# A change to a kernel

A Trainium2 kernel in raw Bass. Each change is traced through the code before it is run; then its result is given, and at the end why.

## The inputs

From the reference program:

~~~python
kernel_name = 'mk_audio_tower_d1_tok_audfeat512_r4_ed8c6d'
~~~

The reference program's inputs, by name, type and shape:

~~~text
x: float32 [64, 375, 128]
L0_tok_W_in: float32 [4, 128, 128]
L0_tok_b_in: float32 [4, 128]
L0_tok_W_out: float32 [4, 128, 128]
L0_tok_b_out: float32 [4, 128]
L0_tok_core_diag: float32 [5, 128]
L0_attn_Q: float32 [8, 128, 128]
L0_attn_V: float32 [8, 128, 16]
L0_ffn_gate_w: float32 [8, 128]
L0_ffn_w1: float32 [8, 512, 128]
L0_ffn_w2: float32 [8, 128, 512]
L0_ffn_w3: float32 [8, 512, 128]
L0_ffn_sw1: float32 [512, 128]
L0_ffn_sw2: float32 [128, 512]
~~~

## The kernel

This version passes the check below. Parts that the changes do not touch are left out, as marked.

~~~python
from contextlib import ExitStack
import concourse.bass as bass
from concourse import mybir
F32 = mybir.dt.float32
BF16 = mybir.dt.bfloat16
I32 = mybir.dt.int32
U32 = mybir.dt.uint32
ALU = mybir.AluOpType
ACT = mybir.ActivationFunctionType
AX = mybir.AxisListType
D = 128
BATCH = 64
FRAMES = 374
TOK = FRAMES // 2
PAIRS = BATCH // 2
HALF = 192
COLS = 2 * HALF
RT = COLS // 128
M1 = TOK - 128
# ... lines 20 to 26 stand in the diff
INNER = 512
# ... lines 28 to 34 stand in the diff
EPS = 1e-5
FIRST_FULL, LAST_FULL = 4, PAIRS - 4
BANKED = 4
LISTED = 8
SHARED_UP = ((PAIRS, 0), (PAIRS, 4), (PAIRS, 6), (PAIRS, 8), (PAIRS, 11), (PAIRS + 1, 2))
SHARED_DOWN = ((PAIRS, 4), (PAIRS, 7), (PAIRS, 9), (PAIRS + 1, 1), (PAIRS + 1, 5))
# ... lines 41 to 47 stand in the diff
def wait_apart(eng, sem, count, met):
    if not isinstance(count, int):
        count = eng.to_reg(count)
        eng.wait_ge(met, 1)
    wait(eng, sem, count)
def iterations(eng, step):
    for it in range(-2, FIRST_FULL):
# ... lines 55 to 59 left out
    for it in range(FIRST_FULL + 2 * turns, PAIRS + 2):
        step(it, it % 2)
def tiles(eng, step, ready=None):
    for t in range(LISTED):
        step(t, t, 0)
    if ready:
        ready()
    with eng.Fori(1, TILES // LISTED - 1) as turn:
        for n in range(LISTED):
            step(turn * LISTED + n, n, turn)
    for t in range((TILES // LISTED - 1) * LISTED, TILES):
        step(t, t % LISTED, t // LISTED)
def has(tile):
    return not isinstance(tile, int) or 0 <= tile < TILES
def runs(pair):
    return not isinstance(pair, int) or 0 <= pair < PAIRS
def tower(nc, xT, w_in, b_in, w_out, b_out, core, q_w, v_w, gate_w, w1, w3, w2, sw1, sw2, out):
    ctx = ExitStack()
    with ctx:
        def sb(name, shape, dt=F32):
            return ctx.enter_context(nc.sbuf_tensor(name, shape, dt))
        def sem(name):
            return ctx.enter_context(nc.semaphore(name))
# ... lines 83 to 95 left out
        sw1_sb = sb("sw1_sb", [128, INNER])
        sw2_sb = sb("sw2_sb", [128, INNER])
        ident = sb("ident", [128, 128])
        before = sb("before", [128, 128], BF16)
# ... lines 100 to 102 left out
        valid_hi = sb("valid_hi", [128, RT])
        valid = sb("valid", [128, RT])
        pad_far = sb("pad_far", [128, RT])
        xin = sb("xin", [128, 2, FRAMES])
        x_sq = sb("x_sq", [128, 2, FRAMES])
        xl = [sb(f"xl{i}", [128, 2, FRAMES]) for i in range(LAYERS)]
        sq = [sb(f"sq{i}", [128, 2, FRAMES]) for i in range(LAYERS)]
        z = [sb(f"z{i}", [128, 2, FRAMES]) for i in range(LAYERS + 1)]
        z_sum = sb("z_sum", [128, 2, FRAMES])
        pooled = sb("pooled", [128, COLS])
# ... lines 113 to 119 left out
        xnT = [sb(f"xnT{i}", [128, COLS]) for i in range(2)]
        QX = HEADS * COLS
# ... lines 122 to 125 left out
        prob = [wide[:, 2 * QX:2 * QX + 3 * COLS].rearrange("p (r n) -> p r n", r=3),
# ... lines 127 to 143 stand in the diff
        top_f = sb("top_f", [128, RT])
        is_top = sb("is_top", [128, RT, E])
        chosen = sb("chosen", [128, RT, E], BF16)
        place = sb("place", [128, RT, E])
# ... lines 148 to 157 stand in the diff
        zero8 = sb("zero8", [1, E])
        list_start = sb("list_start", [1, E])
        count = sb("count", [1, E])
# ... lines 161 to 163 left out
        past_n = sb("past_n", [1, TILES, E])
        t_exp = sb("t_exp", [1, TILES])
# ... lines 166 to 182 stand in the diff
        pT0_ps, pT1_ps, pv_ps, d_ps = bank
        mix_ps, b_ps = side_ps[:, 0:512], side_ps[:, 512:1024]
        up_ps = (pT0_ps, pT1_ps, score_ps[:, 0:512], score_ps[:, 512:1024])
        y_ps = (d_ps, b_ps)
# ... lines 187 to 200 stand in the diff
            return a * 16 + u - (1 if isinstance(a, int) and a < 2 and u > 0 else 0)
        def last_pair(c):
            return isinstance(c, int) and c == PAIRS - 1
        def scores_in(c, n):
            ps = side_ps if last_pair(c) and n % 4 >= 2 else score_ps
            at = 512 * (n % 2)
            return ps[:, at:at + 2 * TOK].rearrange("p (t n) -> p t n", t=2)
        def scores_free(c, n):
# ... lines 209 to 240 stand in the diff
        def _(sp):
            sp.dma_start(w_in_sb[:, :, :], w_in).then_inc(s["mixer_weights"], 16)
            sp.dma_start(xin[:, :, :], xT[:, 0:2 * FRAMES].rearrange("p (a n) -> p a n", a=2)).then_inc(s["xin_loaded"], 16)
# ... lines 244 to 246 left out
            sp.dma_start(w2_sb[:, :], w2).then_inc(s["expert_weights"], 16)
# ... lines 248 to 270 stand in the diff
                if runs(a) and (not isinstance(nxt, int) or nxt < PAIRS):
                    wait(sp, s["mix_mm"], a * 16 + 2)
                    wait(sp, s["x_squared"], a * 2 + 2)
# ... lines 274 to 294 stand in the diff
                    sp.wait_ge(s["z0_act"], PAIRS * 2)
# ... lines 296 to 303 left out
            sp.wait_ge(s["pT_tr"], PAIRS * STEPS)
            for k in range(PAIRS):
                if 2 <= k < PAIRS - XS:
                    load_xs(k + XS)
                if k < 2 * E:
# ... lines 309 to 337 stand in the diff
                    allow_small_or_imprecise_dtypes=True)
# ... lines 339 to 342 left out
            gp.iota(tile_no[:, :], pattern=[[1, TILES]], base=0, channel_multiplier=0,
                    allow_small_or_imprecise_dtypes=True).then_inc(s["gp_const"], 1)
            gp.wait_ge(s["gp_const"], 5)
            gp.affine_select(out=ident[:, :], in_=ident[:, :], compare_op=ALU.not_equal, fill=1.0,
                             base=0, pattern=[[-1, 128]], channel_multiplier=1).then_inc(s["gp_const"], 1)
            gp.affine_select(out=before[:, :], in_=before[:, :], compare_op=ALU.is_gt, fill=0.0,
# ... lines 349 to 357 stand in the diff
            def step(it, par):
                a, b, d, e = it + 2, it + 1, it - 1, it - 2
                for n in range(STEPS):
# ... lines 361 to 381 left out
                    if runs(a) and n in (5, 8, 9, 11):
                        k = (5, 8, 9, 11).index(n)
                        for h in range(2):
# ... lines 385 to 393 left out
                            right = z[0] if k == 2 else z[i + 1]
# ... lines 395 to 441 stand in the diff
            act.dma_start(core_sb[:, :], core).then_inc(s["core_loaded"], 16)
# ... lines 443 to 458 left out
            def step(it, par):
                a, b, c, d = it + 2, it + 1, it, it - 1
                for n in range(STEPS):
# ... lines 462 to 480 left out
                    if n == 6 and runs(b):
                        wait(act, s["xn_tr"], b + 1)
                        act.activation(xnT[1 - par][:, :], b_ps[:, 0:COLS], ACT.Copy).then_inc(s["xnT_ok"], 1)
                    if runs(c):
                        if m == 0:
                            wait(act, s["pT_tr"], (c * 4 + hp - 1) * 3)
# ... lines 487 to 493 stand in the diff
                        mixer_tanh(a, 4 * hp + 1 + m)
# ... lines 495 to 499 left out
                    if n == 10 and runs(b):
                        wait(act, s["h_out"], b + 1)
                        wait(act, s["h2_ok"], (b - 1) * 2)
                        act.activation(h_res[1 - par][:, :, :], h_raw[:, :, :], ACT.Copy).then_inc(s["h_kept"], 1)
            iterations(act, step)
            for k in range(PAIRS):
                if k >= 2:
# ... lines 507 to 515 stand in the diff
                if has(t):
# ... lines 517 to 534 left out
            xgT_copy(0, 0)
# ... lines 536 to 542 stand in the diff
        def _(dve):
            dve.memset(ones[:, :], 1.0)
            dve.memset(minus_half[:, :], -0.5)
            dve.memset(zero8[:, :], 0.0)
            dve.memset(pooled[:, :], 0.0)
            for p in range(2):
                dve.memset(xv[p][:, :, :, 0:HD], 0.0)
# ... lines 550 to 556 stand in the diff
# ... lines 557 to 560 left out
            for i in range(LAYERS):
# ... lines 562 to 574 stand in the diff
                for t in range(RT):
                    wait_apart(dve, s[stat], n * RT + t + 1, s["gp_const"])
                    dve.bn_aggr(mv[:, t, :], st[:, t, :]).then_inc(s[mean], 1)
            def merge(pair, g, p):
# ... lines 579 to 581 left out
                wait(dve, s["rden_ok"], pair * 2 + g + 1)
                dve.tensor_tensor(attn[:, :, :], tr[:, :, 0:HD],
                                  rden[:, :].rearrange("p (n o) -> p n o", o=1).to_broadcast([128, RT * 4, HD]),
                                  ALU.mult).then_inc(s["attn_ok"], 1)
# ... lines 586 to 593 stand in the diff
            def pool(b, h):
                wait(dve, s["z_added"], b * 8 + 6 + h + 1)
# ... lines 596 to 602 stand in the diff
                src = b_ps[:, 0:COLS].rearrange("p (b n) -> p b n", b=2)
                dve.tensor_copy(qx[p][:, j // 2, :, HALF * (j % 2):HALF * (j % 2) + HALF], src).then_inc(s["qx_ok"], 1)
# ... lines 605 to 610 left out
            def choose(e):
# ... lines 612 to 618 left out
                dve.tensor_copy(top_f[:, :], top_i[:, :, 0]).then_inc(s["topf_ok"], 1)
# ... lines 620 to 625 left out
                dve.tensor_tensor(chosen[:, :, :], is_top[:, :, :],
                                  valid[:, :].rearrange("p (t o) -> p t o", o=1).to_broadcast([128, RT, E]),
                                  ALU.mult).then_inc(s["chosen_ok"], 1)
            def place_rows(e):
                wait(dve, s["rank_mm"], e + 1)
                rank = d_ps[:, 0:RT * E].rearrange("p (t e) -> p t e", t=RT)
                wait(dve, s["next_ok"], e)
                dve.tensor_tensor(place[:, :, :], rank,
                                  next_place[:, :].rearrange("p (o e) -> p o e", o=1).to_broadcast([128, RT, E]),
                                  ALU.add).then_inc(s["place_ok"], 1)
                wait(dve, s["place_ok"], e + 1)
                dve.tensor_tensor(next_place[:, :], next_place[:, :], d_ps[:, RT * E:RT * E + E],
                                  ALU.add).then_inc(s["next_ok"], 1)
                dve.tensor_tensor(place_of[:, :, :], place[:, :, :], chosen[:, :, :], ALU.mult)\
                   .then_inc(s["placeof_ok"], 1)
                wait(dve, s["placeof_ok"], e + 1)
                dve.tensor_reduce(place_f[:, :], place_of[:, :, :], AX.X, ALU.add).then_inc(s["placef_ok"], 1)
                wait(dve, s["placef_ok"], e + 1)
# ... lines 644 to 649 stand in the diff
                dve.tensor_copy(xv[p][:, :, :, 0:HD], heads[:, 0::2, :, :])
                for half in range(2):
                    x = dve.tensor_copy(xv_tail[p][64 * half:64 * half + 64, half, :, 0:HD],
                                        heads[64 * half:64 * half + 64, 1, :, :])
# ... lines 654 to 665 stand in the diff
                    hp, m = divmod(n, 3)
# ... lines 667 to 699 left out
                    if n == 4 and runs(b):
                        wait(dve, s["rstd1_ok"], b + 1)
                        for t in range(RT):
                            dve.tensor_scalar(xn[:, t, :], h_raw[:, t, :], mv1[:, t, 0:1], rstd1[:, t:t + 1],
                                              ALU.subtract, ALU.mult).then_inc(s["xn_ok"], 1)
                    if n == 5 and runs(e):
                        place_rows(e)
                    if n >= 6 and runs(b):
                        qx_copy(b, n - 6 + (n > 9), 1 - par)
                    if n == 7 and runs(d):
# ... lines 710 to 721 stand in the diff
# ... lines 722 to 727 left out
                        dve.tensor_copy(xn2T[:, :], d_ps[:, 0:COLS]).then_inc(s["xn2T_ok"], 1)
            iterations(dve, step)
            n = 0
            def done(ins):
                nonlocal n
                n += 1
# ... lines 734 to 739 stand in the diff
            done(dve.tensor_copy(ntile[:, :], ntile_i[:, :]))
            done(dve.tensor_tensor_scan(ends[:, :], ntile[:, :], zero8[:, :], 0.0, ALU.add, ALU.add))
            for lo, hi in ((0, LISTED), (LISTED, TILES)):
# ... lines 743 to 750 left out
                done(dve.tensor_reduce(t_exp[:, part], past[:, part, :], AX.X, ALU.add))
# ... lines 752 to 759 stand in the diff
            for k in range(len(ADDED) + 1, PAIRS - 1):
                add_shared(k)
            dve.wait_ge(s["up_weights"], 32 * E)
# ... lines 763 to 766 left out
                    dve.tensor_copy(up_w[n % SLOTS][:, 1, :], w3_sb[:, bass.ds(w, INNER)]).then_inc(s["w3_ok"], 1)
# ... lines 768 to 779 left out
            def step2(t, n, turn):
                up_copy(t + 2, n + 2)
# ... lines 782 to 790 stand in the diff
# ... lines 791 to 794 left out
        def _(pe):
# ... lines 796 to 845 left out
            def scores_of(c, n, p):
# ... lines 847 to 855 left out
                for t in range(2):
                    half = t if m == 1 else m // 2
                    if m == 1:
# ... lines 859 to 865 stand in the diff
                wait(pe, s["pTB_ok"], (q * 4 + hp) * 2 + half - 1)
                probs_T(hp, half, 256 * half)
            def tails_T(q, hp):
                wait(pe, s["exp_ok"], q * STEPS + 3 * hp + 3)
# ... lines 870 to 910 left out
            def shared_up(k):
                if k == 0:
                    pe.wait_ge(s["shared_weights"], 32)
                    pe.wait_ge(s["exp_ok"], PAIRS * STEPS)
                pe.wait_ge(xs_in[k % XS], (k // XS + 1) * 16)
# ... lines 916 to 922 stand in the diff
                    pe.wait_ge(s["pTA_ok"], PAIRS * 4)
                    pe.wait_ge(s["pTB_ok"], PAIRS * 8)
                elif k >= 2:
# ... lines 926 to 937 stand in the diff
                a, b, c, d, e = it + 2, it + 1, it, it - 1, it - 2
                for n in range(STEPS):
# ... lines 940 to 985 left out
# ... lines 986 to 992 stand in the diff
                            g = pe.matmul(d_ps[:, t * E:t * E + E], xn2T[:, t * 128:t * 128 + 128],
                                          gate_sb[:, :], start=True, stop=True)
                        g.then_inc(s["gate_mm"], 1)
# ... lines 996 to 1072 left out
    rows = r.results[0]["out_rows"].reshape(BATCH, HALF, D)
    return rows[:, :TOK, :]
~~~

## The check

Each version is built for the chip and then run in the instruction-level simulator with its race detector on. The run must end, and the outputs must be finite and agree with the reference within bounds. A version can fail by a data race, a semaphore race, a deadlock, NaN or inf, wrong values, a read of memory that it has not written, or a refusal by the build. The simulator fills memory that was never written with NaN and refuses most reads of bytes that still belong to an earlier tile.

## Change 1, to the kernel above

~~~diff
--- before.py
+++ after.py
@@ -20,7 +20,6 @@
 LAYERS = 4
 HEADS = 8
 STEPS = 12
-SECOND = 2 * 192 - TOK
 HD = 16
 VW = 32
 E = 8
@@ -28,7 +27,9 @@
 NC = INNER // 128
 TOKENS = BATCH * TOK
 CAP_TILES = -(-TOKENS // 128)
-CAP = CAP_TILES * 128
+REGION = CAP_TILES + 1
+CAP = REGION * 128
+IDW = D + 4
 TILES = (TOKENS + E * 127) // 128
 ROWS = PAIRS * COLS
 NO_ROW = 1 << 20
@@ -41,7 +42,8 @@
 ADDED = ((PAIRS, 5), (PAIRS, 8), (PAIRS + 1, 0), (PAIRS + 1, 3))
 SLOTS = 2
 XS = 4
-FIRST_IDS = PAIRS - 12
+BASES = 4
+FIRST_ROWS = PAIRS - 6
 def wait(eng, sem, count):
     if not (isinstance(count, int) and count <= 0):
         eng.wait_ge(sem, count)
@@ -127,17 +129,19 @@
                 sb("prob1", [128, 3, COLS])]
         w1_sb, w3_sb = wide[:, 0:E * INNER], wide[:, E * INNER:2 * E * INNER]
         pT0 = sb("pT0", [128, HEADS, 2, HALF])
+        pT0_flat = pT0[:, :, :, :].rearrange("p h b n -> p (h b n)")
         pT1 = sb("pT1", [128, HEADS, HALF])
         oT = sb("oT", [128, 2, COLS])
         rden = sb("rden", [128, RT * 4])
         attn = sb("attn", [128, RT * 4, HD])
-        rows = sb("rows", [128, RT, 2 * D])
+        rows = [sb(f"rows{i}", [128, RT, IDW + D]) for i in range(2)]
+        h2 = [r[:, :, IDW:IDW + D] for r in rows]
+        pad_row = sb("pad_row", [128, IDW])
         st2 = sb("st2", [128, RT, 6])
         mv2 = sb("mv2", [128, RT, 2])
         ve2 = sb("ve2", [128, RT])
         rstd2 = sb("rstd2", [128, RT])
-        xn2T_two = sb("xn2T", [128, 2, SECOND])
-        xn2T = xn2T_two[:, :, :].rearrange("p b n -> p (b n)")[:, 0:COLS]
+        xn2T = sb("xn2T", [128, COLS])
         logits = sb("logits", [128, RT, E])
         top = sb("top", [128, RT, 8])
         top_i = sb("top_i", [128, RT, 8], U32)
@@ -148,10 +152,11 @@
         place_of = sb("place_of", [128, RT, E])
         place_f = sb("place_f", [128, RT])
         place_i = sb("place_i", [128, RT], I32)
+        place_all = sb("place_all", [128, PAIRS * RT], I32)
+        row_no = sb("row_no", [128, 1])
+        pad_place = sb("pad_place", [128, E], I32)
         next_place = sb("next_place", [128, E])
         ids_f = sb("ids_f", [128, RT])
-        ids = sb("ids", [128, RT], I32)
-        no_rows = sb("no_rows", [128, (E + 1) * CAP // 128], I32)
         count_i = sb("count_i", [1, E], I32)
         ntile_i = sb("ntile_i", [1, E], I32)
         ntile = sb("ntile", [1, E])
@@ -166,17 +171,21 @@
         t_skip = sb("t_skip", [1, TILES])
         t_row = sb("t_row", [1, TILES])
         t_row2 = sb("t_row2", [1, TILES])
+        t_row3 = sb("t_row3", [1, TILES])
         tab_row = sb("tab_row", [1, TILES], I32)
         tab_w = sb("tab_w", [1, TILES], I32)
-        tile_ids = [sb(f"tile_ids{i}", [128, 1], I32) for i in range(LISTED)]
-        got = [z[i][:, :, :].rearrange("p a n -> p (a n)")[:, 0:2 * D] for i in range(BANKED)]
+        tile_ids = [sb(f"tile_ids{i}", [128, 1], I32) for i in range(2)]
+        z_flat = [z[i][:, :, :].rearrange("p a n -> p (a n)") for i in range(LAYERS + 1)]
+        got = [z_flat[i][:, 0:IDW] for i in range(BANKED)]
+        y_base = [z_flat[i][:, IDW:IDW + D] for i in range(BANKED)]
         xgT = [xn[:, i, :] for i in range(2)]
         res = [h_raw[:, i, :] for i in range(2)]
         half_tanh, gate_u, *hidT = (
             m[:, :, :].rearrange("p a n -> p (a n)")[:, 0:INNER] for m in sq)
-        xs = [m[:, h, :] for m in (xin, x_sq) for h in range(2)]
-        base = [m[:, :, :].rearrange("p a n -> p (a n)")[:, 0:COLS].rearrange("p (t n) -> p t n", t=RT)
-                for m in (z[LAYERS], z_sum)]
+        xs = [m[:, :, :].rearrange("p a n -> p (a n)")[:, 0:COLS] for m in sq]
+        base = [m.rearrange("p (t n) -> p t n", t=RT)
+                for m in (z_flat[LAYERS][:, 0:COLS], z_sum[:, :, :].rearrange("p a n -> p (a n)")[:, 0:COLS],
+                          pooled[:, :], xnT[0][:, :])]
         bank = [ctx.enter_context(nc.psum_tensor(f"bank{i}", [128, 512], F32)) for i in range(4)]
         score_ps = ctx.enter_context(nc.psum_tensor("score_ps", [128, 1024], F32))
         side_ps = ctx.enter_context(nc.psum_tensor("side_ps", [128, 1024], F32))
@@ -187,14 +196,7 @@
         sh_ps = (score_ps[:, 0:512], score_ps[:, 512:1024], mix_ps, b_ps)
         ysh_ps = (pT0_ps, pT1_ps)
         def shared_of(k, c):
-            return xl[2 * (k % 2) + c // 2][:, c % 2, :]
-        def store_base(eng, k):
-            eng.wait_ge(s["base_ok"], k + 1)
-            for t, lo, hi, at in token_pieces():
-                eng.dma_start(row_store[k * COLS + at:k * COLS + at + hi - lo, D:2 * D], base[k % 2][lo:hi, t, :])\
-                   .then_inc(base_out[k % 2], 16)
-        def token_pieces():
-            return ((0, 0, 128, 0), (1, 0, M1, 128), (1, M1, 128, HALF), (2, 0, FRAMES - 256, HALF + 128 - M1))
+            return pT0_flat[:, (4 * (k % 2) + c) * COLS:(4 * (k % 2) + c + 1) * COLS]
         def mix_bank(a, u):
             return pT0_ps if isinstance(a, int) and a < 2 and u % 2 else mix_ps
         def mix_free(a, u):
@@ -209,32 +211,30 @@
             return c * STEPS + n - (3 if last_pair(c) and n >= 4 else 1)
         def probs_T_bank(n):
             return pT0_ps if n % 2 == 0 else pT1_ps
-        lists = nc.dram_tensor("lists", ((E + 1) * CAP, 1), I32, kind="Internal").ap()
-        row_store = nc.dram_tensor("row_store", (ROWS, 2 * D), F32, kind="Internal").ap()
-        xn2_store = nc.dram_tensor("xn2_store", (ROWS, D), F32, kind="Internal").ap()
-        xn2T_store = nc.dram_tensor("xn2T_store", (PAIRS * 128, FRAMES), F32, kind="Internal").ap()
+        sorted_rows = nc.dram_tensor("sorted_rows", (E * CAP + 128, IDW), F32, kind="Internal").ap()
+        sorted_y = nc.dram_tensor("sorted_y", (E * CAP + 128, D), F32, kind="Internal").ap()
+        h2_store = nc.dram_tensor("h2_store", (PAIRS * COLS, D), F32, kind="Internal").ap()
+        xn2T_store = nc.dram_tensor("xn2T_store", (PAIRS * 128, COLS), F32, kind="Internal").ap()
         s = {n: sem(n) for n in (
             "mixer_weights", "biases", "core_loaded", "attn_weights", "expert_weights", "shared_weights",
-            "filled", "lists_cleared",
+            "filled", "dummy_rows", "dummy_y",
             "gp_const", "dve_const", "core_ready",
             "xin_loaded", "x_squared", "mix_mm", "mix_act", "z0_act", "squared", "z_added", "pooled_ok",
             "hT_tr", "h_out", "stat1", "mean1", "var1_eps", "rstd1_ok", "xn_ok", "xn_tr", "xnT_ok",
             "qx_mm", "qx_ok", "xv_mm", "xv_ok", "h_kept",
             "score_mm", "max_ok", "exp_ok", "pT_tr", "pTA_ok", "pTB_ok", "pv_mm", "oT_ok", "oT_tr",
             "rden_ok", "attn_ok", "h2_ok", "stat2", "mean2", "var2_eps", "rstd2_ok", "xn2_ok",
-            "rows_stored", "xn2_tr", "xn2T_ok", "gate_mm", "logits_ok", "top_ok", "topi_ok", "topf_ok",
+            "xn2_tr", "xn2T_ok", "gate_mm", "logits_ok", "top_ok", "topi_ok", "topf_ok",
             "istop_ok", "chosen_ok", "rank_mm", "place_ok", "placeof_ok", "placef_ok", "placei_ok",
-            "next_ok", "ids_stepped", "ids_ok", "scattered",
+            "next_ok", "ids_stepped", "ids_ok", "scattered", "place_kept", "pad_ok", "padded", "y_scattered",
             "table_step", "table_ok",
-            "xn2_stored", "xn2T_stored", "up_weights", "sh_mm", "gelu_ok", "ysh_mm", "base_ok", "w1_ok", "w3_ok",
+            "h2_stored", "xn2T_stored", "up_weights", "sh_mm", "gelu_ok", "ysh_mm", "base_ok", "w1_ok", "w3_ok",
             "up_mm", "x_tr", "xgT_ok", "tanh_ok", "gate_ok", "hid_ok",
-            "down_mm", "res_ok")}
-        ids_in = [sem(f"ids_in{i}") for i in range(LISTED)]
+            "tile_ids_ok", "down_mm", "res_ok")}
         xs_in = [sem(f"xs_in{i}") for i in range(XS)]
-        base_in = [sem(f"base_in{i}") for i in range(2)]
-        base_out = [sem(f"base_out{i}") for i in range(2)]
+        base_in = [sem(f"base_in{i}") for i in range(BASES)]
         got_in = [sem(f"got_in{i}") for i in range(BANKED)]
-        base_got = [sem(f"base_got{i}") for i in range(BANKED)]
+        y_in = [sem(f"y_in{i}") for i in range(BANKED)]
         stored = [sem(f"stored{i}") for i in range(2)]
         block = ctx.enter_context(nc.Block())
         @block.sync
@@ -248,23 +248,25 @@
             sp.dma_start(sw1_sb[:, :], sw1).then_inc(s["shared_weights"], 16)
             sp.dma_start(sw2_sb[:, :], sw2).then_inc(s["shared_weights"], 16)
             sp.wait_ge(s["filled"], 1)
-            sp.dma_start(lists.rearrange("(p n) a -> p (n a)", p=128), no_rows[:, :]).then_inc(s["lists_cleared"], 16)
+            sp.dma_start(sorted_rows[E * CAP:E * CAP + 128, :], pad_row[:, :]).then_inc(s["dummy_rows"], 16)
+            sp.dma_start(sorted_y[E * CAP:E * CAP + 128, :], pad_row[:, 0:D]).then_inc(s["dummy_y"], 16)
             def load_xs(k):
                 if k >= XS:
                     sp.wait_ge(s["sh_mm"], (k - XS) * NC + NC)
                 sp.wait_ge(s["xn2T_stored"], (k + 1) * 16)
                 sp.dma_start(xs[k % XS], xn2T_store[k * 128:k * 128 + 128, :]).then_inc(xs_in[k % XS], 16)
-            def load_ids(t, n, turn):
-                wait(sp, stored[n % 2], ((turn - 1) * (LISTED // 2) + n // 2 + 1) * 16)
-                place_t = sp.value_load(tab_row[0:1, bass.ds(t, 1)], min_val=0, max_val=(E + 1) * CAP_TILES - 1)
-                sp.dma_start(tile_ids[n][:, :], lists[bass.ds(place_t * 128, 128), :]).then_inc(ids_in[n], 16)
             def load_base(k):
-                if k >= 2:
-                    sp.wait_ge(base_out[k % 2], k // 2 * 64)
-                sp.wait_ge(s["rows_stored"], (k + 1) * 80)
-                for t, lo, hi, at in token_pieces():
-                    sp.dma_start(base[k % 2][lo:hi, t, :], row_store[k * COLS + at:k * COLS + at + hi - lo, D:2 * D])\
-                      .then_inc(base_in[k % 2], 16)
+                if k >= BASES:
+                    sp.wait_ge(s["y_scattered"], (k - BASES + 1) * RT * 16)
+                sp.wait_ge(s["h2_stored"], (k + 1) * 16)
+                sp.dma_start(base[k % BASES], h2_store[k * COLS:(k + 1) * COLS, :].rearrange("(t p) x -> p t x", t=RT))\
+                  .then_inc(base_in[k % BASES], 16)
+            def load_rows(t, n):
+                place_t = sp.value_load(tab_row[0:1, bass.ds(t, 1)], min_val=0, max_val=E * REGION)
+                sp.dma_start(got[n % BANKED], sorted_rows[bass.ds(place_t * 128, 128), :]).then_inc(got_in[n % BANKED], 16)
+                return place_t
+            def load_y(place_t, n):
+                sp.dma_start(y_base[n % BANKED], sorted_y[bass.ds(place_t * 128, 128), :]).then_inc(y_in[n % BANKED], 16)
             def step(it, par):
                 a, d = it + 2, it - 1
                 nxt = a + 1
@@ -274,21 +276,18 @@
                     src = xT[:, bass.ds(nxt * (2 * FRAMES), 2 * FRAMES)]
                     sp.dma_start(xin[:, :, :], src.rearrange("p (a n) -> p a n", a=2)).then_inc(s["xin_loaded"], 16)
                 if isinstance(it, int) and it == PAIRS:
+                    sp.wait_ge(s["hT_tr"], PAIRS)
+                    sp.wait_ge(s["xv_mm"], PAIRS)
+                    sp.wait_ge(s["score_mm"], PAIRS * STEPS)
                     for k in range(2):
+                        load_base(k + 2)
                         load_xs(k + XS)
                 if runs(d):
-                    wait(sp, s["xn2_ok"], d * RT + RT)
-                    for t, lo, hi, at in ((0, 0, 128, 0), (1, 0, 64, 128), (1, 64, SECOND - 128, HALF + TOK),
-                                          (1, SECOND - 128, 128, HALF), (2, 0, 128, 256 - SECOND + HALF)):
-                        sp.dma_start(row_store[bass.ds(d * COLS + at, hi - lo), :], rows[lo:hi, t, :])\
-                          .then_inc(s["rows_stored"], 16)
-                        sp.dma_start(xn2_store[bass.ds(d * COLS + at, hi - lo), :], rows[lo:hi, t, 0:D])\
-                          .then_inc(s["xn2_stored"], 16)
-                    if isinstance(it, int) and it == PAIRS:
-                        load_base(2)
+                    wait(sp, s["h2_ok"], d * 2 + 2)
+                    sp.dma_start(h2_store[bass.ds(d * COLS, COLS), :].rearrange("(t p) x -> p t x", t=RT), h2[1 - par])\
+                      .then_inc(s["h2_stored"], 16)
                     wait(sp, s["xn2T_ok"], d + 1)
-                    sp.dma_start(xn2T_store[bass.ds(d * 128, 128), :].rearrange("p (b n) -> p b n", b=2),
-                                 xn2T_two[:, :, 0:TOK]).then_inc(s["xn2T_stored"], 16)
+                    sp.dma_start(xn2T_store[bass.ds(d * 128, 128), :], xn2T[:, :]).then_inc(s["xn2T_stored"], 16)
                 if isinstance(it, int) and it == PAIRS - 2:
                     sp.wait_ge(s["mix_mm"], PAIRS * 16)
                     sp.wait_ge(s["x_squared"], PAIRS * 2)
@@ -309,29 +308,35 @@
                     w_sb, w_up = (w1_sb, w1) if k % 2 == 0 else (w3_sb, w3)
                     part = slice(k // 2 * INNER, k // 2 * INNER + INNER)
                     sp.dma_start(w_sb[:, part], w_up[:, part]).then_inc(s["up_weights"], 16)
-                if 2 <= k < PAIRS - 1:
-                    load_base(k + 1)
-                if k == FIRST_IDS:
+                if 2 <= k < PAIRS - 2:
+                    load_base(k + 2)
+                if k == FIRST_ROWS:
+                    sp.wait_ge(s["dummy_rows"], 16)
+                    sp.wait_ge(s["dummy_y"], 16)
                     sp.wait_ge(s["scattered"], 16 * PAIRS * RT)
+                    sp.wait_ge(s["padded"], 16 * E)
                     sp.wait_ge(s["table_ok"], 4)
-                if FIRST_IDS <= k < FIRST_IDS + LISTED:
-                    load_ids(k - FIRST_IDS, k - FIRST_IDS, 0)
-            store_base(sp, PAIRS - 1)
-            def more_ids(t, n, turn):
-                if has(t + LISTED):
-                    load_ids(t + LISTED, n, turn + 1)
-            tiles(sp, more_ids)
+                    first = [load_rows(t, t) for t in range(BANKED)]
+            sp.wait_ge(s["y_scattered"], 16 * PAIRS * RT)
+            for t in range(BANKED):
+                load_y(first[t], t)
+            def more_rows(t, n, turn):
+                if has(t + BANKED):
+                    wait(sp, s["tile_ids_ok"], t + 1)
+                    load_y(load_rows(t + BANKED, n), n)
+            tiles(sp, more_rows)
             for par in range(2):
                 sp.wait_ge(stored[par], 16 * ((TILES + 1 - par) // 2))
         @block.gpsimd
         def _(gp):
-            gp.memset(no_rows[:, :], NO_ROW).then_inc(s["filled"], 1)
+            gp.memset(pad_row[:, 0:D], 0.0)
+            gp.memset(pad_row[:, D:IDW], float(NO_ROW)).then_inc(s["filled"], 1)
             gp.memset(ident[:, :], 0.0).then_inc(s["gp_const"], 1)
             gp.memset(before[:, :], 1.0).then_inc(s["gp_const"], 1)
-            gp.memset(valid[:, 0:2], 1.0)
-            gp.memset(valid[:, 2:3], 0.0).then_inc(s["gp_const"], 1)
-            gp.memset(valid_hi[:, 0:2], 0.0)
-            gp.memset(valid_hi[:, 2:3], 1.0).then_inc(s["gp_const"], 1)
+            gp.memset(valid[:, :], 1.0).then_inc(s["gp_const"], 1)
+            gp.memset(valid_hi[:, :], 0.0).then_inc(s["gp_const"], 1)
+            gp.iota(row_no[:, :], pattern=[[0, 1]], base=0, channel_multiplier=1,
+                    allow_small_or_imprecise_dtypes=True)
             gp.iota(ids_f[:, :], pattern=[[128, RT]], base=0, channel_multiplier=1,
                     allow_small_or_imprecise_dtypes=True)
             gp.iota(expert_no[:, :], pattern=[[1, E]], base=0, channel_multiplier=0,
@@ -349,9 +354,11 @@
                              base=0, pattern=[[1, 128]], channel_multiplier=-1).then_inc(s["gp_const"], 1)
             gp.affine_select(out=valid[:, 1:2], in_=valid[:, 1:2], compare_op=ALU.is_ge, fill=0.0,
                              base=M1 - 1, pattern=[[0, 1]], channel_multiplier=-1)
+            gp.affine_select(out=valid[:, 2:3], in_=valid[:, 2:3], compare_op=ALU.is_ge, fill=0.0,
+                             base=HALF + TOK - 257, pattern=[[0, 1]], channel_multiplier=-1)
             gp.affine_select(out=valid_hi[:, 1:2], in_=valid_hi[:, 1:2], compare_op=ALU.is_gt, fill=1.0,
-                             base=SECOND - 128, pattern=[[0, 1]], channel_multiplier=-1).then_inc(s["gp_const"], 1)
-            gp.wait_ge(s["dve_const"], 4)
+                             base=HALF - 128, pattern=[[0, 1]], channel_multiplier=-1).then_inc(s["gp_const"], 1)
+            gp.wait_ge(s["dve_const"], 3)
             def square(a, i, h):
                 wait(gp, s["mix_act"], a * 16 + 4 * i + h + 1)
                 gp.tensor_tensor(sq[i][:, h, :], xl[i][:, h, :], xl[i][:, h, :], ALU.mult).then_inc(s["squared"], 1)
@@ -395,47 +402,41 @@
                             gp.tensor_tensor(z_sum[:, h, :], left[:, h, :], right[:, h, :], ALU.add)\
                               .then_inc(s["z_added"], 1)
                     if n == 7 and runs(e):
-                        wait_apart(gp, s["scattered"], e * RT * 16, s["filled"])
+                        wait_apart(gp, s["scattered"], (e - 1) * RT * 16, s["filled"])
                         wait_apart(gp, s["ids_stepped"], e, s["filled"])
-                        gp.tensor_copy(ids[:, :], ids_f[:, :]).then_inc(s["ids_ok"], 1)
+                        gp.tensor_copy(rows[par][:, :, D], ids_f[:, :]).then_inc(s["ids_ok"], 1)
                         wait_apart(gp, s["ids_ok"], e + 1, s["filled"])
                         gp.tensor_scalar(ids_f[:, :], ids_f[:, :], float(COLS), None, ALU.add).then_inc(s["ids_stepped"], 1)
+                        wait_apart(gp, s["xn2_ok"], e * RT + RT, s["filled"])
                         wait_apart(gp, s["placei_ok"], e + 1, s["filled"])
-                        if isinstance(e, int) and e == 0:
-                            gp.wait_ge(s["lists_cleared"], 16)
                         for t in range(RT):
-                            gp.indirect_dma_start(lists, bass.IndirectOffsetOnAxis(ap=place_i[:, t:t + 1], axis=0),
-                                                  ids[:, t:t + 1], None, bounds_check=E * CAP - 1,
+                            gp.indirect_dma_start(sorted_rows,
+                                                  bass.IndirectOffsetOnAxis(ap=place_i[:, t:t + 1], axis=0),
+                                                  rows[par][:, t, 0:IDW], None, bounds_check=E * CAP - 1,
                                                   oob_is_err=False).then_inc(s["scattered"], 16)
             iterations(gp, step)
-            gp.wait_ge(s["rows_stored"], 80 * PAIRS)
-            def gather(t, n, turn):
-                if not has(t):
-                    return
-                wait_apart(gp, ids_in[n % LISTED], (turn + 1 + n // LISTED) * 16, s["filled"])
-                wait_apart(gp, s["res_ok"], t - BANKED + 1, s["filled"])
-                gp.indirect_dma_start(got[n % BANKED][:, :], None, row_store,
-                                      bass.IndirectOffsetOnAxis(ap=tile_ids[n % LISTED][:, :], axis=0),
-                                      bounds_check=ROWS - 1, oob_is_err=False).then_inc(got_in[n % BANKED], 16)
+            gp.wait_ge(s["pad_ok"], 1)
+            for e in range(E):
+                gp.indirect_dma_start(sorted_rows, bass.IndirectOffsetOnAxis(ap=pad_place[:, e:e + 1], axis=0),
+                                      pad_row[:, :], None, bounds_check=E * CAP - 1,
+                                      oob_is_err=False).then_inc(s["padded"], 16)
+            gp.wait_ge(s["place_kept"], PAIRS)
+            for k in range(PAIRS):
+                gp.wait_ge(s["base_ok"], k + 1)
+                for t in range(RT):
+                    gp.indirect_dma_start(sorted_y,
+                                          bass.IndirectOffsetOnAxis(ap=place_all[:, k * RT + t:k * RT + t + 1], axis=0),
+                                          base[k % BASES][:, t, :], None, bounds_check=E * CAP - 1,
+                                          oob_is_err=False).then_inc(s["y_scattered"], 16)
             def scatter(t, n, turn):
-                gather(t + BANKED, n + BANKED, turn)
+                wait_apart(gp, got_in[n % BANKED], (turn * (LISTED // BANKED) + n // BANKED + 1) * 16, s["filled"])
+                wait_apart(gp, stored[n % 2], (turn * (LISTED // 2) + n // 2) * 16, s["filled"])
                 wait_apart(gp, s["res_ok"], t + 1, s["filled"])
-                gp.indirect_dma_start(out, bass.IndirectOffsetOnAxis(ap=tile_ids[n][:, :], axis=0),
+                gp.tensor_copy(tile_ids[n % 2][:, :], got[n % BANKED][:, D:D + 1]).then_inc(s["tile_ids_ok"], 1)
+                wait_apart(gp, s["tile_ids_ok"], t + 1, s["filled"])
+                gp.indirect_dma_start(out, bass.IndirectOffsetOnAxis(ap=tile_ids[n % 2][:, :], axis=0),
                                       res[n % 2][:, :], None, bounds_check=ROWS - 1,
                                       oob_is_err=False).then_inc(stored[n % 2], 16)
-            def gather_first(t, src, cols, ready):
-                gp.indirect_dma_start(got[t][:, cols], None, src,
-                                      bass.IndirectOffsetOnAxis(ap=tile_ids[t][:, :], axis=0),
-                                      bounds_check=ROWS - 1, oob_is_err=False).then_inc(ready, 16)
-            gp.wait_ge(s["xn2_stored"], 80 * PAIRS)
-            for t in range(BANKED):
-                gp.wait_ge(ids_in[t], 16)
-                gather_first(t, xn2_store, slice(0, D), got_in[t])
-            for par in range(2):
-                gp.wait_ge(base_out[par], PAIRS // 2 * 64)
-            for t in range(BANKED):
-                gp.wait_ge(s["x_tr"], t + 1)
-                gather_first(t, row_store, slice(0, 2 * D), base_got[t])
             tiles(gp, scatter)
         @block.scalar
         def _(act):
@@ -487,7 +488,7 @@
                         wait(act, s["max_ok"], c * STEPS + n + 1)
                         for t in range(2):
                             row, half = (2, t) if m == 1 else (t, m // 2)
-                            e = act.activation(prob[hp % 2][:, row, half * SECOND:half * SECOND + TOK],
+                            e = act.activation(prob[hp % 2][:, row, half * HALF:half * HALF + TOK],
                                                scores_in(c, n)[:, t, :], ACT.Exp, bias=neg_max[:, n % 4, t:t + 1])
                         e.then_inc(s["exp_ok"], 1)
                     if runs(a) and m != 2:
@@ -507,9 +508,7 @@
                     act.wait_ge(s["ysh_mm"], k - 1)
                 for c in range(NC):
                     act.wait_ge(s["sh_mm"], k * NC + c + 1)
-                    act.activation(shared_of(k, c), sh_ps[c][:, 0:FRAMES], ACT.Gelu).then_inc(s["gelu_ok"], 1)
-                if 1 <= k < PAIRS - 1:
-                    store_base(act, k - 1)
+                    act.activation(shared_of(k, c), sh_ps[c][:, 0:COLS], ACT.Gelu).then_inc(s["gelu_ok"], 1)
             act.wait_ge(s["up_weights"], 32 * E)
             act.wait_ge(s["table_ok"], 4)
             def up_copy(t, n):
@@ -536,7 +535,6 @@
             up_copy(0, 0)
             xgT_copy(1, 1)
             up_copy(1, 1)
-            store_base(act, PAIRS - 2)
             activate(0, 0)
             tiles(act, step2)
         @block.vector
@@ -550,7 +548,8 @@
                 dve.memset(xv[p][:, :, :, HD:HD + 1], 1.0)
                 dve.memset(xv[p][:, :, :, HD + 1:VW], 0.0)
                 dve.memset(xv_tail[p][:, :, :, :], 0.0)
-                dve.memset(prob[p][:, :, TOK:SECOND], 0.0)
+                dve.memset(prob[p][:, :, TOK:HALF], 0.0)
+                dve.memset(prob[p][:, :, HALF + TOK:COLS], 0.0)
             dve.memset(rden[:, :], 0.0).then_inc(s["dve_const"], 1)
             dve.wait_ge(s["dve_const"], 1)
             for p in range(2):
@@ -562,13 +561,11 @@
                 w = dve.tensor_scalar(w_out_c[:, i, :], w_out_sb[:, i, :], core_abs[:, i + 1:i + 2], None, ALU.mult)
             w.then_inc(s["core_ready"], 1)
             dve.wait_ge(s["gp_const"], 8)
-            dve.scalar_tensor_tensor(ids_f[:, :], valid_hi[:, :], float(HALF - SECOND), ids_f[:, :], ALU.mult, ALU.add)\
-               .then_inc(s["dve_const"], 1)
             dve.tensor_tensor(valid[:, :], valid[:, :], valid_hi[:, :], ALU.add).then_inc(s["dve_const"], 1)
-            dve.wait_ge(s["dve_const"], 3)
+            dve.wait_ge(s["dve_const"], 2)
             dve.tensor_scalar(pad_far[:, :], valid[:, :], -float(NO_ROW), float(NO_ROW), ALU.mult, ALU.add)\
                .then_inc(s["dve_const"], 1)
-            dve.wait_ge(s["dve_const"], 4)
+            dve.wait_ge(s["dve_const"], 3)
             def layernorm(src, st, mv, stat, mean, n):
                 for t in range(RT):
                     dve.bn_stats(st[:, t, :], src[t]).then_inc(s[stat], 1)
@@ -586,8 +583,8 @@
                 wait(dve, s["attn_ok"], pair * 2 + g + 1)
                 wait(dve, s["h_kept"], pair + 1)
                 if g == 0:
-                    wait(dve, s["rows_stored"], pair * 80)
-                dve.tensor_tensor(rows[:, :, D + 64 * g:D + 64 * g + 64],
+                    wait(dve, s["h2_stored"], (pair - 1) * 16)
+                dve.tensor_tensor(h2[p][:, :, 64 * g:64 * g + 64],
                                   h_res[p][:, :, 64 * g:64 * g + 64],
                                   attn[:, :, :].rearrange("p (t h) v -> p t (h v)", t=RT),
                                   ALU.add).then_inc(s["h2_ok"], 1)
@@ -596,7 +593,7 @@
                 if h == 0:
                     wait(dve, s["hT_tr"], b)
                 pairs = z_sum[:, h, :].rearrange("p (n two) -> p n two", two=2)
-                dve.tensor_tensor(pooled[:, h * SECOND:h * SECOND + TOK], pairs[:, :, 0], pairs[:, :, 1],
+                dve.tensor_tensor(pooled[:, h * HALF:h * HALF + TOK], pairs[:, :, 0], pairs[:, :, 1],
                                   ALU.add).then_inc(s["pooled_ok"], 1)
             def qx_copy(b, j, p):
                 wait(dve, s["qx_mm"], b * 8 + j + 1)
@@ -644,6 +641,8 @@
                 wait(dve, s["scattered"], e * RT * 16)
                 dve.tensor_tensor(place_i[:, :], place_f[:, :], pad_far[:, :], ALU.add)\
                    .then_inc(s["placei_ok"], 1)
+                dve.tensor_tensor(place_all[:, bass.ds(e * RT, RT)], place_f[:, :], pad_far[:, :], ALU.add)\
+                   .then_inc(s["place_kept"], 1)
             def values_copy(c, p):
                 wait(dve, s["xv_mm"], c + 1)
                 heads = b_ps[:, 0:384].rearrange("p (c h v) -> p c h v", c=3, h=HEADS)
@@ -654,12 +653,10 @@
                 x.then_inc(s["xv_ok"], 1)
             def add_shared(k):
                 y = ysh_ps[k % 2]
-                dve.wait_ge(base_in[k % 2], (k // 2 + 1) * 64)
+                dve.wait_ge(base_in[k % BASES], (k // BASES + 1) * 16)
                 dve.wait_ge(s["ysh_mm"], k + 1)
-                dve.tensor_tensor(base[k % 2][:, 0:2, :], base[k % 2][:, 0:2, :],
-                                  y[:, 0:256].rearrange("p (t n) -> p t n", t=2), ALU.add)
-                dve.tensor_tensor(base[k % 2][0:FRAMES - 256, 2, :], base[k % 2][0:FRAMES - 256, 2, :],
-                                  y[0:FRAMES - 256, 256:384], ALU.add).then_inc(s["base_ok"], 1)
+                dve.tensor_tensor(base[k % BASES], base[k % BASES],
+                                  y[:, 0:COLS].rearrange("p (t n) -> p t n", t=RT), ALU.add).then_inc(s["base_ok"], 1)
             def step(it, par):
                 b, c, d, e = it + 1, it, it - 1, it - 2
                 for n in range(STEPS):
@@ -710,12 +707,12 @@
                         merge(d, 1, 1 - par)
                     if n == 7 and runs(d):
                         wait(dve, s["h2_ok"], d * 2 + 2)
-                        layernorm([rows[:, t, D:2 * D] for t in range(RT)], st2, mv2, "stat2", "mean2", d)
+                        layernorm([h2[1 - par][:, t, :] for t in range(RT)], st2, mv2, "stat2", "mean2", d)
                     if n == 9 and runs(d):
                         wait(dve, s["rstd2_ok"], d + 1)
-                        wait(dve, s["xn2_stored"], d * 80)
+                        wait(dve, s["scattered"], (d - 1) * RT * 16)
                         for t in range(RT):
-                            dve.tensor_scalar(rows[:, t, 0:D], rows[:, t, D:2 * D], mv2[:, t, 0:1],
+                            dve.tensor_scalar(rows[1 - par][:, t, 0:D], h2[1 - par][:, t, :], mv2[:, t, 0:1],
                                               rstd2[:, t:t + 1], ALU.subtract, ALU.mult).then_inc(s["xn2_ok"], 1)
                     if n == 9 and runs(b):
                         qx_copy(b, 4, 1 - par)
@@ -734,6 +731,8 @@
                 ins.then_inc(s["table_step"], 1)
                 dve.wait_ge(s["table_step"], n)
             dve.wait_ge(s["next_ok"], PAIRS)
+            dve.tensor_tensor(pad_place[:, :], next_place[:, :], row_no[:, :].to_broadcast([128, E]), ALU.add)\
+               .then_inc(s["pad_ok"], 1)
             done(dve.tensor_tensor(count[:, :], next_place[0:1, :], list_start[:, :], ALU.subtract))
             done(dve.tensor_scalar(count_i[:, :], count[:, :], 127.0, None, ALU.add))
             done(dve.tensor_scalar(ntile_i[:, :], count_i[:, :], 7, None, ALU.arith_shift_right))
@@ -752,8 +751,9 @@
                 done(dve.tensor_tensor(past_n[:, part, :], past[:, part, :], over_tiles(ntile[:, :]), ALU.mult))
                 done(dve.tensor_reduce(t_skip[:, part], past_n[:, part, :], AX.X, ALU.add))
                 done(dve.tensor_tensor(t_row[:, part], tile_no[:, part], t_skip[:, part], ALU.subtract))
-                done(dve.tensor_scalar(t_row2[:, part], t_exp[:, part], float(CAP_TILES), None, ALU.mult))
-                dve.tensor_tensor(tab_row[:, part], t_row2[:, part], t_row[:, part], ALU.add)\
+                done(dve.tensor_scalar(t_row2[:, part], t_exp[:, part], float(REGION), None, ALU.mult))
+                done(dve.tensor_tensor(t_row3[:, part], t_row2[:, part], t_row[:, part], ALU.add))
+                dve.tensor_scalar(tab_row[:, part], t_row3[:, part], float(E * REGION), None, ALU.min)\
                    .then_inc(s["table_ok"], 1)
                 dve.tensor_scalar(tab_w[:, part], t_exp[:, part], float(E - 1), float(INNER), ALU.min, ALU.mult)\
                    .then_inc(s["table_ok"], 1)
@@ -782,9 +782,8 @@
                 hidden(t + 1, n + 1)
                 wait(dve, stored[n % 2], (turn * (LISTED // 2) + n // 2) * 16)
                 wait(dve, s["down_mm"], t + 1)
-                if isinstance(t, int) and t < BANKED:
-                    dve.wait_ge(base_got[t], 16)
-                dve.tensor_tensor(res[n % 2][:, :], got[n % BANKED][:, D:2 * D], y_ps[n % 2][:, 0:D], ALU.add)\
+                wait(dve, y_in[n % BANKED], (turn * (LISTED // BANKED) + n // BANKED + 1) * 16)
+                dve.tensor_tensor(res[n % 2][:, :], y_base[n % BANKED], y_ps[n % 2][:, 0:D], ALU.add)\
                    .then_inc(s["res_ok"], 1)
             up_copy(0, 0)
             up_copy(1, 1)
@@ -859,7 +858,7 @@
                         q = qx[p][:, hp, half, 128:256]
                     else:
                         q = qx[p][:, hp, half, 256 * t:256 * t + 128]
-                    v = pe.matmul(out[:, t, :], q, xnT[p][:, half * SECOND:half * SECOND + TOK], start=True, stop=True)
+                    v = pe.matmul(out[:, t, :], q, xnT[p][:, half * HALF:half * HALF + TOK], start=True, stop=True)
                 v.then_inc(s["score_mm"], 1)
             def main_T(q, hp, half):
                 wait(pe, s["exp_ok"], q * STEPS + 3 * hp + 2 + half)
@@ -916,7 +915,7 @@
                 for c in range(NC):
                     if k > 0:
                         pe.wait_ge(s["gelu_ok"], (k - 1) * NC + c + 1)
-                    pe.matmul(sh_ps[c][:, 0:FRAMES], sw1_sb[:, c * 128:c * 128 + 128], xs[k % XS],
+                    pe.matmul(sh_ps[c][:, 0:COLS], sw1_sb[:, c * 128:c * 128 + 128], xs[k % XS],
                               start=True, stop=True).then_inc(s["sh_mm"], 1)
             def shared_down(k):
                 if k == 0:
@@ -926,12 +925,11 @@
                     pe.wait_ge(s["base_ok"], k - 1)
                 y = ysh_ps[k % 2]
                 for t in range(RT):
-                    count = min(128, FRAMES - 128 * t)
                     for c in range(NC):
                         if t == 0:
                             pe.wait_ge(s["gelu_ok"], k * NC + c + 1)
-                        m = pe.matmul(y[0:count, t * 128:t * 128 + 128],
-                                      shared_of(k, c)[:, t * 128:t * 128 + count],
+                        m = pe.matmul(y[:, t * 128:t * 128 + 128],
+                                      shared_of(k, c)[:, t * 128:t * 128 + 128],
                                       sw2_sb[:, c * 128:c * 128 + 128], start=(c == 0), stop=(c == NC - 1))
                 m.then_inc(s["ysh_mm"], 1)
             def step(it, par):
@@ -986,7 +984,7 @@
                     if n == 10 and runs(d):
                         wait(pe, s["xn2_ok"], d * RT + RT)
                         three_transposes(lambda t: d_ps[:, t * 128:t * 128 + 128],
-                                         lambda t: rows[:, t, 0:D], s["xn2_tr"])
+                                         lambda t: rows[1 - par][:, t, 0:D], s["xn2_tr"])
                     if n == 0 and runs(e):
                         wait(pe, s["xn2T_ok"], e + 1)
                         for t in range(RT):
~~~

### Trace

1. Diff, in order.
 - Constants: SECOND goes; REGION, CAP = REGION*128, IDW = 132, BASES = 4 and FIRST_ROWS = 26 arrive.
 - SBUF: rows become two buffers [128, 3, 260] with h2 views; pad_row, place_all, pad_place, row_no and t_row3 are new. got and y_base lie in z[0..3], xs in sq, base in z[4], z_sum, pooled and xnT[0], and shared_of in pT0.
 - DRAM: sorted_rows, sorted_y and h2_store replace lists, row_store and xn2_store.
 - Semaphores: h2_stored, y_scattered, padded, place_kept, pad_ok, tile_ids_ok, y_in, dummy_rows and dummy_y are new.
 - SP: load_base, load_rows, load_y and the h2 store change.
 - GpSimd: row scatter, pad scatter, y scatter and final scatter change.
 - ACT and DVE: prob columns, shared widths, place_all and the table change.
 - PE: 384-column shared matmuls and the score slice at half * HALF.

2. Shapes. COLS = 384 and RT = 3. CAP_TILES = ceil(11968/128) = 94, so REGION = 95 and CAP = 12160. The highest load is E*REGION*128 + 128 = 97408 rows, exactly E*CAP + 128, so it fits. pT0 holds 8*2*192 = 3072 elements and shared_of uses 8*384 = 3072. z_flat is 748 wide and y_base ends at 260. sh_ps uses 384 fp32, inside one 2 KiB bank. These all fit.

3. Pad columns. prob is zeroed in 187:192 and 379:384, and exp writes 0:187 and 192:379, so all 384 columns are written. pooled is memset and the new half offset is 192, so its pads stay 0. `valid` column 2 uses base 192+187-257 = 122: partitions 0 to 122 are rows 256 to 378, matching the 187 tokens from 192. Closed.

4. rows slots. At it = d+1 DVE writes rows[1-par], slot d%2; at it = e+2 GpSimd reads rows[par], slot e%2. These agree. DVE waits for `scattered` at (d-1)*48. Could scatters of pair d-1 help to meet that? They need placei_ok of d-1, before which DVE waits `scattered, e * RT * 16` = (d-1)*48. The older scatters are therefore complete, and this count is sound.

5. h2 slots. `wait(dve, s["h2_stored"], (pair - 1) * 16)` guards h2[pair%2], last used by pair-2.
 - Pair 0: count -16, skipped. Pair 1: count 0, skipped.
 - Pair 2: count 16, meant as the store of pair 0.
 - SP stores with `sp.wait_ge/wait(sp, s["h2_ok"], d*2+2)`, then waits xn2T_ok and goes on; it does not wait on h2_stored between the stores of pairs 0 and 1.
 Question: can the stores of pairs 0 and 1 both be in flight when DVE waits for 16? Pair 1's merge had no h2_stored wait, so its store can be issued while pair 0's is unfinished. The other printed users of h2_stored are the load_base calls, which come near the end.

6. Each store raises h2_stored by 16. The Trainium skill's DMA page says a DMA's sixteen increments come from engines that finish independently, and that two DMAs in flight on one semaphore can meet a threshold before the earlier one has landed; it asks for one semaphore per in-flight slot. Being on one SP queue does not by itself order the two stores' increments, since completion is not FIFO there. With 15 increments of store 0 and 1 of store 1, the value is 16 and, if no other wait held it, DVE would overwrite h2[0] while store 0 may still read it.
 A middle trip, pair 16: the count is 240. Store 15 may be open. Last trip, pair 31: count 480, and store 30 may be open.
 Could xn2T_stored close it? That semaphore belongs to other DMAs; whether it orders the h2 stores is left open. The removed code waited for `pair * 80`, every increment issued so far, and had no such gap.

7. y_scattered. load_base(4) waits for 1*3*16 = 48 before reusing base[0]. GpSimd issues three scatters per pair and then only waits base_ok k+1. Bases 1, 2 and 3 come from loads needing no y_scattered, so pairs 1 to 3 can add increments while pair 0's scatter still reads base[0]. At k = 16 the count is 13*48, with pairs 13 to 15 possibly in flight. This is a fault of the kind looked for in step 6.

8. stored, got_in and y_in. stored is split by parity, and each reuse waits for every earlier DMA of that parity; got_in and y_in are split over four slots. For t = 8, tile_ids_ok at 5 precedes the load into slot 0. Counts for t = 88: turn 11, n 0, got_in 23*16, which is t//4+1 = 23. Closed.

9. Deadlock. load_base(4) needs y_scattered, which needs pad_ok and base_ok 1. DVE gives pad_ok right after its iterations, before the remaining shared additions, and add_shared(0) sits in the iterations. more_rows waits tile_ids_ok t+1, which follows res_ok, and the first four tiles are preloaded. No cycle appears in the printed lines.

10. Unwritten bytes. The scatter source is rows[par][:, t, 0:132]. DVE writes 0:128 and GpSimd writes column 128; columns 129 to 131 have no printed writer. No compute reads got beyond column 128. In sorted_y, slots past an expert's count are never written, since the pad scatter goes only to sorted_rows. load_y brings them into y_base and DVE adds them into res. Their id is NO_ROW, above ROWS-1, so the final scatter drops them. NaN therefore passes through an addition but misses the output. This is a second possible failure, depending on whether such a read or intermediate is refused.

11. pT0 reuse. Gelu for k = 0 writes pT0 after sh_mm. What orders it behind PE's last reads of pT0 is not traced here, so nothing is concluded.

12. Weighing. The h2_stored wait at pair 2 is likely ambiguous and arises in the first few iterations; y_scattered repeats it near the end. The unwritten columns are copied earlier but not used in arithmetic, and the sorted_y pads come last. The forecast is a semaphore race on h2_stored, with the unwritten reads as the alternative.

Verdict before the run: it fails with a semaphore race (chance of passing: 22 in 100).

### Result

The version read memory that it had not written, or went out of bounds.

~~~text
RuntimeError: Attempt to read data for sbuf tensor rows0 (id: 68) accessed memory that's partially uninitialized
~~~

## Trying a fix

Step 10 found it: rows0 in the message is rows[0], whose columns 129 to 131 no printed line writes though the scatter reads `0:IDW`; rows[1] is alike. The step's unwritten pad places of sorted_y are the same slip. Both need written bytes before their reads.

~~~diff
--- before.py
+++ after.py
@@ -315,5 +315,5 @@
                     sp.wait_ge(s["dummy_y"], 16)
                     sp.wait_ge(s["scattered"], 16 * PAIRS * RT)
-                    sp.wait_ge(s["padded"], 16 * E)
+                    sp.wait_ge(s["padded"], 32 * E)
                     sp.wait_ge(s["table_ok"], 4)
                     first = [load_rows(t, t) for t in range(BANKED)]
@@ -420,4 +420,7 @@
                 gp.indirect_dma_start(sorted_rows, bass.IndirectOffsetOnAxis(ap=pad_place[:, e:e + 1], axis=0),
                                       pad_row[:, :], None, bounds_check=E * CAP - 1,
+                                      oob_is_err=False).then_inc(s["padded"], 16)
+                gp.indirect_dma_start(sorted_y, bass.IndirectOffsetOnAxis(ap=pad_place[:, e:e + 1], axis=0),
+                                      pad_row[:, 0:D], None, bounds_check=E * CAP - 1,
                                       oob_is_err=False).then_inc(s["padded"], 16)
             gp.wait_ge(s["place_kept"], PAIRS)
@@ -549,4 +552,5 @@
                 dve.memset(xv[p][:, :, :, HD + 1:VW], 0.0)
                 dve.memset(xv_tail[p][:, :, :, :], 0.0)
+                dve.memset(rows[p][:, :, D + 1:IDW], 0.0)
                 dve.memset(prob[p][:, :, TOK:HALF], 0.0)
                 dve.memset(prob[p][:, :, HALF + TOK:COLS], 0.0)
~~~

The memsets precede `dve_const`, on which GpSimd waits before any scatter, and nothing overwrites these columns. The new pad scatters write rows past each expert's count, disjoint from the real ones, and 2 * E of them give exactly 32 * E, awaited before load_y. The hidden risk is large: the wait on y_scattered in step 7 remains ambiguous, and a semaphore race may now show. Chance of passing: 30 in 100.

The patched version failed with a semaphore race.

~~~text
SemaphoreRace: SP (I-246) waits for semaphore $172 y_scattered >= 48, which can be met by Pool (I-2041) (incremented it to 16), Pool (I-2044) (incremented it to 32), Pool (I-2047) (incremented it to 48) and also by Pool (I-2071) (incremented it to 160), Pool (I-2074) (incremented it to 176), Pool (I-2077) (incremented it to 192): on hardware the wait may pass after either.
~~~

### A second try, on top of the first

The unwritten-read fault is gone; a race that it hid now shows. SP waits for y_scattered >= 48 in load_base(4), meaning pair 0's three scatters (to 16, 32, 48). GpSimd waits only for base_ok before each pair's scatters, and bases 1 to 3 were loaded without y_scattered, so pair 3's three (to 160, 176, 192) are ordered after neither that wait nor pair 0's increments. Step 7 foresaw this. One semaphore per base slot cures it: the slot's next scatter needs the load behind the wait. h2_stored may have the same fault: merge of pair 2 counts store 0 while store 1 may run, and load_base counts likewise; whether xn2T_stored orders these stores was left open in step 6. It gets one semaphore per h2 slot too, with both waits recounted.

~~~diff
--- before.py
+++ after.py
@@ -227,11 +227,13 @@
             "xn2_tr", "xn2T_ok", "gate_mm", "logits_ok", "top_ok", "topi_ok", "topf_ok",
             "istop_ok", "chosen_ok", "rank_mm", "place_ok", "placeof_ok", "placef_ok", "placei_ok",
-            "next_ok", "ids_stepped", "ids_ok", "scattered", "place_kept", "pad_ok", "padded", "y_scattered",
+            "next_ok", "ids_stepped", "ids_ok", "scattered", "place_kept", "pad_ok", "padded",
             "table_step", "table_ok",
-            "h2_stored", "xn2T_stored", "up_weights", "sh_mm", "gelu_ok", "ysh_mm", "base_ok", "w1_ok", "w3_ok",
+            "xn2T_stored", "up_weights", "sh_mm", "gelu_ok", "ysh_mm", "base_ok", "w1_ok", "w3_ok",
             "up_mm", "x_tr", "xgT_ok", "tanh_ok", "gate_ok", "hid_ok",
             "tile_ids_ok", "down_mm", "res_ok")}
         xs_in = [sem(f"xs_in{i}") for i in range(XS)]
         base_in = [sem(f"base_in{i}") for i in range(BASES)]
+        y_scattered = [sem(f"y_scattered{i}") for i in range(BASES)]
+        h2_stored = [sem(f"h2_stored{i}") for i in range(2)]
         got_in = [sem(f"got_in{i}") for i in range(BANKED)]
         y_in = [sem(f"y_in{i}") for i in range(BANKED)]
@@ -258,6 +260,6 @@
             def load_base(k):
                 if k >= BASES:
-                    sp.wait_ge(s["y_scattered"], (k - BASES + 1) * RT * 16)
-                sp.wait_ge(s["h2_stored"], (k + 1) * 16)
+                    sp.wait_ge(y_scattered[k % BASES], k // BASES * RT * 16)
+                sp.wait_ge(h2_stored[k % 2], (k // 2 + 1) * 16)
                 sp.dma_start(base[k % BASES], h2_store[k * COLS:(k + 1) * COLS, :].rearrange("(t p) x -> p t x", t=RT))\
                   .then_inc(base_in[k % BASES], 16)
@@ -286,5 +288,5 @@
                     wait(sp, s["h2_ok"], d * 2 + 2)
                     sp.dma_start(h2_store[bass.ds(d * COLS, COLS), :].rearrange("(t p) x -> p t x", t=RT), h2[1 - par])\
-                      .then_inc(s["h2_stored"], 16)
+                      .then_inc(h2_stored[1 - par], 16)
                     wait(sp, s["xn2T_ok"], d + 1)
                     sp.dma_start(xn2T_store[bass.ds(d * 128, 128), :], xn2T[:, :]).then_inc(s["xn2T_stored"], 16)
@@ -318,5 +320,6 @@
                     sp.wait_ge(s["table_ok"], 4)
                     first = [load_rows(t, t) for t in range(BANKED)]
-            sp.wait_ge(s["y_scattered"], 16 * PAIRS * RT)
+            for i in range(BASES):
+                sp.wait_ge(y_scattered[i], 16 * (PAIRS // BASES) * RT)
             for t in range(BANKED):
                 load_y(first[t], t)
@@ -431,5 +434,5 @@
                                           bass.IndirectOffsetOnAxis(ap=place_all[:, k * RT + t:k * RT + t + 1], axis=0),
                                           base[k % BASES][:, t, :], None, bounds_check=E * CAP - 1,
-                                          oob_is_err=False).then_inc(s["y_scattered"], 16)
+                                          oob_is_err=False).then_inc(y_scattered[k % BASES], 16)
             def scatter(t, n, turn):
                 wait_apart(gp, got_in[n % BANKED], (turn * (LISTED // BANKED) + n // BANKED + 1) * 16, s["filled"])
@@ -588,5 +591,5 @@
                 wait(dve, s["h_kept"], pair + 1)
                 if g == 0:
-                    wait(dve, s["h2_stored"], (pair - 1) * 16)
+                    wait(dve, h2_stored[p], (pair - p) * 8)
                 dve.tensor_tensor(h2[p][:, :, 64 * g:64 * g + 64],
                                   h_res[p][:, :, 64 * g:64 * g + 64],
~~~

Each base slot gets 48 per use, so the reuse count is k // 4 * 48 and the final total 384. Each h2 slot gets 16 per store; for pair 2 in slot 0 the count is 16, for pair 31 in slot 1 it is 240. Later increments in a slot follow the wait that guards it. The four extra semaphores should fit. Reuse of pT0 and the tail loops has not been reached with certainty, so another hidden fault is possible. Chance of passing: 66 in 100.

The patched version passed the check.

The run confirms that, with these changes together, the build and simulator raise no objection; it was not run on a chip. The `y_scattered` split cures the reported race. The `sorted_y` pad scatters were not tested alone, and no run reported that fault or a race on `h2_stored`. One wait is wider than it needs to be: `sp.wait_ge(s["padded"], 32 * E)` also holds `load_rows` for pads that only `load_y` needs.

## Why change 1 failed

The deciding rule of the first fault is the check's stated one: a read of never-written memory fails, and a DMA source is a read. Before the change both halves of `rows`, `0:D` and `D:2 * D`, had a DVE writer, and the list scatter read only `ids[:, t:t + 1]`.

On a chip these three columns would be stray bytes carried through `sorted_rows` into `got`. The printed compute read past the features is only `got[n % BANKED][:, D:D + 1]`, so this fault is the checker's objection only.

The second fault falls under another rule: an increment that a wait did not count is safe when it is ordered after that wait or after the increments that the wait counted, and here neither held. Before the change `base_out` was split by `k % 2`, and a slot's next store had to follow the reload behind its wait.

The trace in hindsight. Step 10 reached the first fault. Step 12 set it behind the semaphore because the columns are "copied earlier but not used in arithmetic", as if a DMA source were no read. The slice `rows[par][:, t, 0:IDW]` reads them on every schedule.

The first choice, steps 5 and 6, was not reported by any run. The second run got as far as `load_base(4)`, past the merge of pair 2, with the single `s["h2_stored"]` still in place. The patched version splits the semaphore by slot.

Step 7 was borne out once the unwritten read was gone: the second run stopped on `y_scattered`. The verdict thus had the right kind of fault for what lay behind the first, but step 12 ranked the wrong semaphore first. Step 10's unwritten `sorted_y` pads were never reported; the first try already filled them.

To carry over. When a change widens a record that a DMA moves, list the writer of every column in the source slice, padding included. Under a checker that refuses unwritten reads, rank a certain gap that the run meets early above a race that it meets later, and still mend the race, since the gap can hide it.
